# A change to a kernel

A Trainium2 kernel in raw Bass. Each change is traced through the code before it is run; then its result is given, and at the end why.

## The reference

~~~python
import numpy as np
import jax
import jax.numpy as jnp
def _softmax(x, axis=-1):
    return jax.nn.softmax(x, axis=axis)
def _gelu(x):
    return jax.nn.gelu(x, approximate=True)
def _silu(x):
    return jax.nn.silu(x)
def _sigmoid(x):
    return jax.nn.sigmoid(x)
def _layernorm(x, axis=-1, eps=1e-05):
    m = jnp.mean(x, axis=axis, keepdims=True)
    v = jnp.var(x, axis=axis, keepdims=True)
    return (x - m) / jnp.sqrt(v + eps)
def _scatter_add(tgt, idx, src, axis=0):
    return tgt.at[idx].add(src)
def _segment_sum(src, seg, n):
    return jax.ops.segment_sum(src, seg, n)
kernel_name = 'mk_adj_resnorm_d1_adj_r2_c579a3'
def setup_inputs(seed: int=0):
    np.random.seed(seed)
    _w = jnp.asarray
    def _rec_inputs():
        import jax
        import jax.numpy as jnp
        _gk = jax.random.key(seed)
        x = -0.0002928 + 1 * jax.random.normal(jax.random.fold_in(_gk, 1), (4096, 256), jnp.float32)
        _a = jax.random.bernoulli(jax.random.fold_in(_gk, 2), 0.00195312, (4096, 4096))
        _a = jnp.logical_or(_a, jnp.swapaxes(_a, -1, -2))
        _a = jnp.logical_or(_a, jnp.eye(4096, dtype=bool))
        _af = _a.astype(jnp.float32)
        _af = _af * jax.random.uniform(jax.random.fold_in(_gk, 3), (4096, 4096), jnp.float32, 0.05, 5.41998)
        adj = _af
        return (x, adj)
    x, adj = _rec_inputs()
    def _L0_gnn_setup():
        import jax, jax.numpy as jnp
        import numpy as np
        N = 4096
        D = 256
        EPS = 1e-12
        key = jax.random.key(seed)
        k1, k2 = jax.random.split(key)
        cur = jax.random.normal(k1, (N, D), dtype=jnp.float32)
        incidence_m = jax.random.normal(k2, (N, N), dtype=jnp.float32)
        return {'cur': cur, 'incidence_m': incidence_m}
    _L0_gnn_all = _L0_gnn_setup()
    _L0_gnn_in = {k: v for k, v in _L0_gnn_all.items() if k in ()}
    del _L0_gnn_all
    return {'x': x, 'adj': adj}
def reference(x, adj):
    import jax
    import jax.numpy as jnp
    def _L0_gnn_ref(cur, incidence_m):
        import jax, jax.numpy as jnp
        import numpy as np
        N = 4096
        D = 256
        EPS = 1e-12
        mask = incidence_m > 0
        head = jax.lax.stop_gradient(mask.astype(incidence_m.dtype))
        head = head / jnp.maximum(jnp.sqrt(jnp.sum(head * head, axis=-1, keepdims=True)), EPS)
        inc = incidence_m + head
        edge_fea = inc @ cur
        edge_degree = jnp.sum(inc, axis=-1, keepdims=True)
        return edge_fea / edge_degree
    x = _layernorm(x + _L0_gnn_ref(x, adj), axis=-1)
    return x
_drawn_inputs = setup_inputs
def setup_inputs(seed=0):
    import zlib
    import numpy as np
    out = dict(_drawn_inputs(seed))
    spreads = {}
    factors = {}
    for name, (base, spread) in spreads.items():
        noise = np.random.default_rng([zlib.crc32(name.encode()), seed]).standard_normal(out[name].shape)
        drawn = base * np.exp(spread * noise) if base else spread * noise
        out[name] = jnp.asarray(drawn.astype(out[name].dtype))
    for name, factor in factors.items():
        out[name] = (out[name] * factor).astype(out[name].dtype)
    return out
~~~

## The kernel

This version passes the check below.

~~~python
import concourse.bass as bass
from concourse import mybir
from contextlib import ExitStack
def gnn_resnorm_kernel(nc: bass.Bass, x: bass.AP, adj: bass.AP, out: bass.AP):
    fp32 = mybir.dt.float32
    fp32r = mybir.dt.float32r
    bf16 = mybir.dt.bfloat16
    ALU = mybir.AluOpType
    ACT = mybir.ActivationFunctionType
    P = 128
    N, D = x.shape
    TILES = N // P
    SQ = 32
    G = P // SQ
    COLS = N // G
    B = COLS // SQ
    NATIVE = 8
    SPLIT = B - NATIVE
    EPS = 1e-5
    SIGN_SCALE = 2.0 ** 60
    SIGN_BIAS = -2.0 ** -90
    SLOT = 16 * G
    adj_v = adj.rearrange("(t q r) (g c) -> t g r q c", q=G, r=SQ, g=G)
    x_v = x.rearrange("(g b j) d -> g j b d", g=G, j=SQ)
    x_rows = x.rearrange("(t p) d -> t p d", p=P)
    out_rows = out.rearrange("(t p) d -> t p d", p=P)
    ctx = ExitStack()
    with ctx:
        def sb(name, shape, dt):
            return ctx.enter_context(nc.sbuf_tensor(name, shape, dt))
        def pb(name, shape, dt):
            return ctx.enter_context(nc.psum_tensor(name, shape, dt))
        def sem(name):
            return ctx.enter_context(nc.semaphore(name))
        raw = sb("raw", [P, 2, G, COLS], fp32)
        inc = sb("inc", [P, G, COLS], fp32)
        incT = sb("incT", [P, 2, B, G, SQ], fp32)
        inc_hi = sb("inc_hi", [P, 2, SPLIT, G, SQ], fp32r)
        inc_lo = sb("inc_lo", [P, 2, SPLIT, G, SQ], fp32r)
        x_split = sb("x_split", [P, SPLIT, 2, D], fp32r)
        x_native = sb("x_native", [P, NATIVE, D], fp32)
        xres = sb("xres", [P, 2, D], fp32)
        sign_out = sb("sign_out", [P, COLS], bf16)
        sign_sum = sb("sign_sum", [P, 2, G], fp32)
        count = sb("count", [P, 2, G], fp32)
        norm = sb("norm", [P, 2, G], fp32)
        deg_part = sb("deg_part", [P, 2, G], fp32)
        half = sb("half", [P, G], fp32)
        quarter = sb("quarter", [P, 1], fp32)
        minus_half = sb("minus_half", [P, 1], fp32)
        sign_bias = sb("sign_bias", [P, 1], fp32)
        quad_sum = sb("quad_sum", [P, P], fp32)
        own_quarter = sb("own_quarter", [P, G], fp32)
        deg_pick = sb("deg_pick", [P, G], fp32)
        deg = sb("deg", [P, 1], fp32)
        rdeg = sb("rdeg", [P, 1], fp32)
        y_main = sb("y_main", [P, D], fp32)
        y = sb("y", [P, 2, D], fp32)
        stats = sb("stats", [P, 6], fp32)
        stats_seen = sb("stats_seen", [P, 1], fp32)
        mean_var = sb("mean_var", [P, 2, 2], fp32)
        var_eps = sb("var_eps", [P, 2], fp32)
        rstd = sb("rstd", [P, 2], fp32)
        result = sb("result", [P, 2, D], fp32)
        scaled = [pb(f"scaled{i}", [P, COLS], fp32) for i in range(2)]
        edge = [pb(f"edge{i}", [P, 512], fp32) for i in range(2)]
        count_ps = pb("count_ps", [P, 512], fp32)
        deg_ps = pb("deg_ps", [P, 512], fp32)
        raw_in = [[sem(f"raw_in{s}{q}") for q in range(G)] for s in range(2)]
        x_in = [sem(f"x_in{i}") for i in range(3)]
        x_native_in = sem("x_native_in")
        x_hi_ready = sem("x_hi_ready")
        x_hi_act_ready = sem("x_hi_act_ready")
        x_lo_ready = sem("x_lo_ready")
        xres_in = [sem(f"xres_in{s}") for s in range(2)]
        consts_ready = sem("consts_ready")
        const_step = sem("const_step")
        signs_ready = sem("signs_ready")
        count_summed = sem("count_summed")
        count_ready = sem("count_ready")
        norm_ready = sem("norm_ready")
        scaled_ready = sem("scaled_ready")
        inc_ready = sem("inc_ready")
        incT_ready = sem("incT_ready")
        hi_ready = sem("hi_ready")
        hi_pool_ready = sem("hi_pool_ready")
        lo_ready = sem("lo_ready")
        edge_ready = sem("edge_ready")
        deg_summed = sem("deg_summed")
        dve_step = sem("dve_step")
        y_ready = sem("y_ready")
        var_ready = sem("var_ready")
        rstd_ready = sem("rstd_ready")
        result_ready = sem("result_ready")
        stored = [sem(f"stored{s}") for s in range(2)]
        block = ctx.enter_context(nc.Block())
        PAIRS = TILES // 2
        XB = 8
        X_CHUNKS = SPLIT // XB
        ACT_HI = [0, 3]
        POOL_HI = [1, 2]
        STEPS = 5
        def x_stage(c):
            if c < 2:
                half_buf = incT[:, 1, :, :, :].rearrange("p b q j -> p (b q j)")[:, c * XB * D:(c + 1) * XB * D]
            else:
                half_buf = raw[:, 1, 0:2, :].rearrange("p q c -> p (q c)")
            return half_buf.rearrange("p (b d) -> p b d", d=D)
        def x_part(c, h):
            return x_split[:, XB * c:XB * (c + 1), h, :]
        def hi_of(s, q):
            return inc_hi[:, s, :, q, :]
        @block.sync
        def _(sp):
            def load_quarter(t, s, q, reuse):
                if reuse:
                    sp.wait_ge(inc_ready, G * t - 2 * G + q + 1)
                for g in range(G):
                    sp.dma_start(raw[SQ * g:SQ * (g + 1), s, q, :], adj_v[t, g, :, q, :]).then_inc(raw_in[s][q], 16)
            def load_residual(t, s, reuse):
                if reuse:
                    sp.wait_ge(y_ready, t - 1)
                sp.dma_start(xres[:, s, :], x_rows[t]).then_inc(xres_in[s], 16)
            def store(t, s):
                sp.wait_ge(result_ready, t + 1)
                sp.dma_start(out_rows[t], result[:, s, :]).then_inc(stored[s], 16)
            for q in range(G):
                load_quarter(0, 0, q, False)
            for g in range(G):
                sp.dma_start(x_native[SQ * g:SQ * (g + 1), :, :], x_v[g, :, SPLIT:B, :]).then_inc(x_native_in, 16)
            for c in range(X_CHUNKS):
                for g in range(G):
                    sp.dma_start(x_stage(c)[SQ * g:SQ * (g + 1)], x_v[g, :, XB * c:XB * (c + 1), :]).then_inc(x_in[c], 16)
            for q in (2, 3, 0, 1):
                if q == 0:
                    sp.wait_ge(x_lo_ready, X_CHUNKS)
                load_quarter(1, 1, q, False)
            for s in range(2):
                for q in range(G):
                    load_quarter(2 + s, s, q, True)
                load_residual(s, s, False)
            with sp.Fori(2, PAIRS) as u:
                for s in range(2):
                    t = 2 * u + s
                    for q in range(G):
                        load_quarter(t, s, q, True)
                    store(t - 4, s)
                    load_residual(t - 2, s, True)
            for s in range(2):
                store(TILES - 4 + s, s)
                load_residual(TILES - 2 + s, s, True)
            for s in range(2):
                store(TILES - 2 + s, s)
            for s in range(2):
                sp.wait_ge(stored[s], 16 * PAIRS)
        @block.scalar
        def _(act):
            def sign_quarter(t, s, u, q, first=False, reuse=True):
                act.wait_ge(raw_in[s][q], (u + 1) * SLOT)
                if not first:
                    act.wait_ge(signs_ready, G * t + q)
                if q == 0 and reuse:
                    act.wait_ge(count_summed, t - 1)
                nc.scalar.activation(sign_out[:, :], raw[:, s, q, :], ACT.Sign, scale=SIGN_SCALE,
                                     bias=sign_bias[:, 0:1], accum_out=sign_sum[:, s, q:q + 1]).then_inc(signs_ready, 1)
            def scale_quarter(t, s, q, reuse):
                if q == 0:
                    act.wait_ge(norm_ready, t + 1)
                if reuse or q >= 2:
                    act.wait_ge(inc_ready, G * t + q - 1)
                nc.scalar.mul(scaled[q % 2][:, :], raw[:, s, q, :], norm[:, s, q:q + 1]).then_inc(scaled_ready, 1)
            def round_quarter(t, s, q, reuse):
                if reuse:
                    act.wait_ge(edge_ready, t - 1)
                act.wait_ge(incT_ready, G * t + q + 1)
                nc.scalar.copy(hi_of(s, q), incT[:, s, 0:SPLIT, q, :]).then_inc(hi_ready, 1)
            act.wait_ge(consts_ready, 1)
            def tile(t, s, u, reuse_scaled=True, reuse_hi=True, signs1=True, signs2=True):
                if signs1:
                    sign_quarter(t + 1, 1 - s, u + s, 2)
                scale_quarter(t, s, 2, reuse_scaled)
                if signs1:
                    sign_quarter(t + 1, 1 - s, u + s, 3)
                round_quarter(t, s, 0, reuse_hi)
                scale_quarter(t, s, 3, reuse_scaled)
                if signs2:
                    sign_quarter(t + 2, s, u + 1, 0)
                    sign_quarter(t + 2, s, u + 1, 1)
                if signs1:
                    scale_quarter(t + 1, 1 - s, 0, True)
                    scale_quarter(t + 1, 1 - s, 1, True)
                round_quarter(t, s, 3, reuse_hi)
            for q in range(G):
                sign_quarter(0, 0, 0, q, first=(q == 0), reuse=False)
            scale_quarter(0, 0, 0, False)
            scale_quarter(0, 0, 1, False)
            for c in range(2, X_CHUNKS):
                act.wait_ge(x_in[c], SLOT)
                nc.scalar.copy(x_part(c, 0), x_stage(c)).then_inc(x_hi_act_ready, 1)
            sign_quarter(1, 1, 0, 0, reuse=False)
            sign_quarter(1, 1, 0, 1, reuse=False)
            tile(0, 0, 0, reuse_scaled=False, reuse_hi=False)
            tile(1, 1, 0, reuse_hi=False)
            with act.Fori(1, PAIRS - 1) as u:
                tile(2 * u, 0, u)
                tile(2 * u + 1, 1, u)
            tile(TILES - 2, 0, PAIRS - 1, signs2=False)
            tile(TILES - 1, 1, PAIRS - 1, signs1=False, signs2=False)
        @block.gpsimd
        def _(pool):
            nc.gpsimd.memset(quad_sum[:, :], 0.0).then_inc(const_step, 1)
            nc.gpsimd.memset(half[:, :], 0.5)
            nc.gpsimd.memset(minus_half[:, :], -0.5)
            nc.gpsimd.memset(sign_bias[:, :], SIGN_BIAS)
            nc.gpsimd.memset(own_quarter[:, :], 0.0).then_inc(const_step, 1)
            pool.wait_ge(const_step, 2)
            for g in range(G):
                v = quad_sum[:, :].rearrange("p (g j) -> p g j", g=G)
                nc.gpsimd.affine_select(out=v, in_=v, compare_op=ALU.not_equal, fill=0.5, base=-SQ * g,
                                        pattern=[[0, G], [-1, SQ]], channel_multiplier=1).then_inc(const_step, 1)
                pool.wait_ge(const_step, 3 + g)
            for g in range(G):
                last = nc.gpsimd.memset(own_quarter[SQ * g:SQ * (g + 1), g:g + 1], 2.0)
            last.then_inc(consts_ready, 1)
            def norm_of(t, s):
                pool.wait_ge(count_ready, t + 1)
                nc.gpsimd.tensor_tensor(norm[:, s, :], count[:, s, :], half[:, :], ALU.pow).then_inc(norm_ready, 1)
            def rstd_of(t, s):
                pool.wait_ge(var_ready, t + 1)
                nc.gpsimd.tensor_tensor(rstd[:, s:s + 1], var_eps[:, s:s + 1], minus_half[:, :],
                                        ALU.pow).then_inc(rstd_ready, 1)
            def round_quarter(t, s, q, reuse):
                if reuse:
                    pool.wait_ge(edge_ready, t - 1)
                pool.wait_ge(incT_ready, G * t + q + 1)
                nc.gpsimd.tensor_tensor(quarter[:, :], half[:, 0:1], half[:, 0:1], ALU.mult)
                nc.gpsimd.tensor_scalar(hi_of(s, q), incT[:, s, 0:SPLIT, q, :], 1.0, 1.0,
                                        ALU.mult, ALU.mult).then_inc(hi_pool_ready, 1)
            def low_quarter(t, s, q):
                if q in ACT_HI:
                    pool.wait_ge(hi_ready, len(ACT_HI) * t + ACT_HI.index(q) + 1)
                else:
                    pool.wait_ge(hi_pool_ready, len(POOL_HI) * t + POOL_HI.index(q) + 1)
                nc.gpsimd.tensor_tensor(inc_lo[:, s, :, q, :], incT[:, s, 0:SPLIT, q, :], hi_of(s, q).bitcast(fp32),
                                        ALU.subtract).then_inc(lo_ready, 1)
            norm_of(0, 0)
            def tile(t, s, reuse=True, more=True):
                low_quarter(t, s, 0)
                if more:
                    norm_of(t + 1, 1 - s)
                round_quarter(t, s, 1, reuse)
                low_quarter(t, s, 1)
                if reuse:
                    rstd_of(t - 2, s)
                round_quarter(t, s, 2, reuse)
                low_quarter(t, s, 2)
                low_quarter(t, s, 3)
            tile(0, 0, reuse=False)
            tile(1, 1, reuse=False)
            with pool.Fori(1, PAIRS - 1) as u:
                tile(2 * u, 0)
                tile(2 * u + 1, 1)
            tile(TILES - 2, 0)
            tile(TILES - 1, 1, more=False)
            for s in range(2):
                rstd_of(TILES - 2 + s, s)
        @block.vector
        def _(dve):
            def split_x(c):
                if c < 2:
                    dve.wait_ge(x_in[c], SLOT)
                    nc.vector.tensor_copy(x_part(c, 0), x_stage(c)).then_inc(x_hi_ready, 1)
                    dve.wait_ge(x_hi_ready, c + 1)
                else:
                    dve.wait_ge(x_hi_act_ready, c - 1)
                nc.vector.tensor_tensor(x_part(c, 1), x_stage(c), x_part(c, 0).bitcast(fp32),
                                        ALU.subtract).then_inc(x_lo_ready, 1)
            def count_of(t, s):
                dve.wait_ge(count_summed, t + 1)
                nc.vector.tensor_scalar(count[:, s, :], count_ps[:, 0:G], float(N // 2), 1.0,
                                        ALU.add, ALU.max).then_inc(count_ready, 1)
            def inc_quarter(t, s, q, reuse, reuse_deg):
                if reuse:
                    dve.wait_ge(incT_ready, G * t - G + q + 1)
                if reuse_deg and q == 0:
                    dve.wait_ge(deg_summed, t - 1)
                dve.wait_ge(scaled_ready, G * t + q + 1)
                nc.vector.scalar_tensor_tensor(inc[:, q, :], raw[:, s, q, :], 0.0, scaled[q % 2][:, :],
                                               ALU.is_gt, ALU.add,
                                               accum_out=deg_part[:, s, q:q + 1]).then_inc(inc_ready, 1)
            def transpose_quarter(t, s, q, reuse):
                if reuse:
                    dve.wait_ge(edge_ready, t - 1)
                dve.wait_ge(inc_ready, G * t + q + 1)
                nc.vector.transpose(incT[:, s, :, q, :],
                                    inc[:, q, :].rearrange("p (b j) -> p b j", j=SQ)).then_inc(incT_ready, 1)
            def residual(t, s, u):
                def step(ins, k):
                    ins.then_inc(dve_step, 1)
                def after(k):
                    dve.wait_ge(dve_step, STEPS * t + k)
                dve.wait_ge(deg_summed, t + 1)
                step(nc.vector.scalar_tensor_tensor(deg_pick[:, :], deg_ps[:, 0:G], 1.0, own_quarter[:, :],
                                                    ALU.mult, ALU.mult, accum_out=deg[:, :]), 1)
                yield
                after(1)
                step(nc.vector.reciprocal(rdeg[:, :], deg[:, :]), 2)
                yield
                dve.wait_ge(edge_ready, t + 1)
                dve.wait_ge(xres_in[s], 16 * (u + 1))
                after(2)
                step(nc.vector.scalar_tensor_tensor(y_main[:, :], edge[s][:, D:2 * D], rdeg[:, :], xres[:, s, :],
                                                    ALU.mult, ALU.add), 3)
                yield
                after(3)
                nc.vector.scalar_tensor_tensor(y[:, s, :], edge[s][:, 0:D], rdeg[:, :], y_main[:, :],
                                               ALU.mult, ALU.add).then_inc(y_ready, 1)
                yield
                dve.wait_ge(y_ready, t + 1)
                step(nc.vector.bn_stats(stats[:, :], y[:, s, :]), 4)
                yield
                after(4)
                nc.vector.tensor_copy(stats_seen[:, :], stats[:, 0:1])
                step(nc.vector.bn_aggr(mean_var[:, s, :], stats[:, :]), 5)
                yield
                after(5)
                nc.vector.tensor_scalar(var_eps[:, s:s + 1], mean_var[:, s, 1:2], EPS, None,
                                        ALU.add).then_inc(var_ready, 1)
                yield
            def normalise(t, s, u, reuse):
                dve.wait_ge(rstd_ready, t + 1)
                if reuse:
                    dve.wait_ge(stored[s], 16 * u)
                nc.vector.tensor_scalar(result[:, s, :], y[:, s, :], mean_var[:, s, 0:1], rstd[:, s:s + 1],
                                        ALU.subtract, ALU.mult).then_inc(result_ready, 1)
            def tile(t, s, u, reuse=True, before=True, reuse_slot=True, norm_before=True, reuse_result=True,
                     more=True, x_chunks=False):
                steps = residual(t - 2, s, u - 1) if before else iter(())
                inc_quarter(t, s, 0, reuse, before)
                next(steps, None)
                if norm_before:
                    normalise(t - 3, 1 - s, u - 2 + s, reuse_result)
                inc_quarter(t, s, 1, reuse, before)
                next(steps, None)
                if x_chunks:
                    split_x(2)
                transpose_quarter(t, s, 0, reuse_slot)
                next(steps, None)
                inc_quarter(t, s, 2, reuse, before)
                next(steps, None)
                if more:
                    count_of(t + 1, 1 - s)
                transpose_quarter(t, s, 1, reuse_slot)
                next(steps, None)
                inc_quarter(t, s, 3, reuse, before)
                next(steps, None)
                transpose_quarter(t, s, 2, reuse_slot)
                next(steps, None)
                transpose_quarter(t, s, 3, reuse_slot)
            split_x(0)
            split_x(1)
            count_of(0, 0)
            tile(0, 0, 0, reuse=False, before=False, reuse_slot=False, norm_before=False, x_chunks=True)
            tile(1, 1, 0, before=False, reuse_slot=False, norm_before=False)
            tile(2, 0, 1, norm_before=False)
            tile(3, 1, 1, reuse_result=False)
            tile(4, 0, 2, reuse_result=False)
            tile(5, 1, 2)
            with dve.Fori(3, PAIRS - 1) as u:
                tile(2 * u, 0, u)
                tile(2 * u + 1, 1, u)
            tile(TILES - 2, 0, PAIRS - 1)
            tile(TILES - 1, 1, PAIRS - 1, more=False)
            normalise(TILES - 3, 1, PAIRS - 2, True)
            for s in range(2):
                for _ in residual(TILES - 2 + s, s, PAIRS - 1):
                    pass
                normalise(TILES - 2 + s, s, PAIRS - 1, True)
        @block.tensor
        def _(pe):
            def sum_counts(t, s, reuse):
                pe.wait_ge(signs_ready, G * t + G)
                if reuse:
                    pe.wait_ge(count_ready, t)
                nc.tensor.matmul(count_ps[:, 0:G], quad_sum[:, :], sign_sum[:, s, :],
                                 start=True, stop=True).then_inc(count_summed, 1)
            def native_products(t, s, reuse, first):
                pe.wait_ge(incT_ready, G * t + G)
                if reuse:
                    pe.wait_ge(y_ready, t - 1)
                if first:
                    pe.wait_ge(x_native_in, 16 * G)
                for n in range(NATIVE):
                    nc.tensor.matmul(edge[s][:, 0:D], incT[:, s, SPLIT + n, :, :].rearrange("p q j -> p (q j)"),
                                     x_native[:, n, :], start=(n == 0), stop=False)
            def split_products(t, s, b0, b1, first):
                if b0 == 0:
                    pe.wait_ge(lo_ready, G * t + G)
                for b in range(b0, b1):
                    if first and b % XB == 0:
                        pe.wait_ge(x_lo_ready, b // XB + 1)
                    for c0, c1 in ((0, D), (D, 2 * D)) if b == 0 else ((0, 2 * D),):
                        nc.tensor.matmul(edge[s][:, c0:c1], inc_hi[:, s, b, :, :].rearrange("p q j -> p (q j)"),
                                         x_split[:, b, :, :].rearrange("p h d -> p (h d)")[:, c0:c1],
                                         start=False, stop=False)
                    last = nc.tensor.matmul(edge[s][:, D:2 * D], inc_lo[:, s, b, :, :].rearrange("p q j -> p (q j)"),
                                            x_split[:, b, 0, :], start=False, stop=(b == SPLIT - 1))
                if b1 == SPLIT:
                    last.then_inc(edge_ready, 1)
            def sum_degrees(t, s, reuse):
                if reuse:
                    pe.wait_ge(dve_step, STEPS * t - STEPS + 1)
                nc.tensor.matmul(deg_ps[:, 0:G], quad_sum[:, :], deg_part[:, s, :],
                                 start=True, stop=True).then_inc(deg_summed, 1)
            pe.wait_ge(consts_ready, 1)
            sum_counts(0, 0, False)
            sum_counts(1, 1, True)
            COUNTS_AT = 4
            DEGREES_AT = 14
            def tile(t, s, reuse=True, counts=True, first=False):
                native_products(t, s, reuse, first)
                split_products(t, s, 0, COUNTS_AT, first)
                if counts:
                    sum_counts(t + 2, s, True)
                split_products(t, s, COUNTS_AT, DEGREES_AT, first)
                sum_degrees(t, s, not first)
                split_products(t, s, DEGREES_AT, SPLIT, first)
            tile(0, 0, reuse=False, first=True)
            tile(1, 1, reuse=False)
            with pe.Fori(1, PAIRS - 1) as u:
                for s in range(2):
                    tile(2 * u + s, s)
            tile(TILES - 2, 0, counts=False)
            tile(TILES - 1, 1, counts=False)
_INS = ["x", "adj"]
def kernel(**inputs):
    import numpy as _np
    import concourse.bacc as _bacc
    from concourse import mybir as _mybir
    from concourse.bass_utils import run_bass_kernel_spmd as _run
    nc = _bacc.Bacc("TRN2", target_bir_lowering=False, num_devices=1)
    arrays, args = {}, []
    for name in _INS:
        a = _np.ascontiguousarray(inputs[name])
        arrays[f"in_{name}_dram"] = a
        args.append(nc.dram_tensor(f"in_{name}_dram", a.shape, _mybir.dt.from_np(a.dtype), kind="ExternalInput").ap())
    shape = inputs["x"].shape
    args.append(nc.dram_tensor("out_0_dram", shape, _mybir.dt.float32, kind="ExternalOutput").ap())
    gnn_resnorm_kernel(nc, *args)
    r = _run(nc, [arrays], core_ids=[0])
    return r.results[0]["out_0_dram"]
~~~

## The check

Each version is built for the chip and then run in the instruction-level simulator with its race detector on. The run must end, and the outputs must be finite and agree with the reference within bounds. A version can fail by a data race, a semaphore race, a deadlock, NaN or inf, wrong values, a read of memory that it has not written, or a refusal by the build. The simulator fills memory that was never written with NaN and refuses most reads of bytes that still belong to an earlier tile.

## Change 1, to the kernel above

~~~diff
--- before.py
+++ after.py
@@ -39,6 +39,7 @@
         inc_lo = sb("inc_lo", [P, 2, SPLIT, G, SQ], fp32r)
         x_split = sb("x_split", [P, SPLIT, 2, D], fp32r)
         x_native = sb("x_native", [P, NATIVE, D], fp32)
+        x_wait = sb("x_wait", [P, 8, D], fp32)
         xres = sb("xres", [P, 2, D], fp32)
         sign_out = sb("sign_out", [P, COLS], bf16)
         sign_sum = sb("sign_sum", [P, 2, G], fp32)
@@ -66,11 +67,12 @@
         edge = [pb(f"edge{i}", [P, 512], fp32) for i in range(2)]
         count_ps = pb("count_ps", [P, 512], fp32)
         deg_ps = pb("deg_ps", [P, 512], fp32)
-        raw_in = [[sem(f"raw_in{s}{q}") for q in range(G)] for s in range(2)]
-        x_in = [sem(f"x_in{i}") for i in range(3)]
+        raw_in = [[sem(f"raw_in{s}{h}") for h in range(2)] for s in range(2)]
+        x_in = [sem(f"x_in{i}") for i in range(2)]
         x_native_in = sem("x_native_in")
         x_hi_ready = sem("x_hi_ready")
-        x_hi_act_ready = sem("x_hi_act_ready")
+        x_hi_pool_ready = sem("x_hi_pool_ready")
+        x_lo_pool_ready = sem("x_lo_pool_ready")
         x_lo_ready = sem("x_lo_ready")
         xres_in = [sem(f"xres_in{s}") for s in range(2)]
         consts_ready = sem("consts_ready")
@@ -104,7 +106,7 @@
             if c < 2:
                 half_buf = incT[:, 1, :, :, :].rearrange("p b q j -> p (b q j)")[:, c * XB * D:(c + 1) * XB * D]
             else:
-                half_buf = raw[:, 1, 0:2, :].rearrange("p q c -> p (q c)")
+                return x_wait[:, :, :]
             return half_buf.rearrange("p (b d) -> p b d", d=D)
         def x_part(c, h):
             return x_split[:, XB * c:XB * (c + 1), h, :]
@@ -112,11 +114,12 @@
             return inc_hi[:, s, :, q, :]
         @block.sync
         def _(sp):
-            def load_quarter(t, s, q, reuse):
-                if reuse:
-                    sp.wait_ge(inc_ready, G * t - 2 * G + q + 1)
+            def load_half(t, s, h, reuse):
+                if reuse:
+                    sp.wait_ge(inc_ready, G * t - 2 * G + 2 * h + 2)
                 for g in range(G):
-                    sp.dma_start(raw[SQ * g:SQ * (g + 1), s, q, :], adj_v[t, g, :, q, :]).then_inc(raw_in[s][q], 16)
+                    sp.dma_start(raw[SQ * g:SQ * (g + 1), s, 2 * h:2 * h + 2, :],
+                                 adj_v[t, g, :, 2 * h:2 * h + 2, :]).then_inc(raw_in[s][h], 16)
             def load_residual(t, s, reuse):
                 if reuse:
                     sp.wait_ge(y_ready, t - 1)
@@ -124,26 +127,26 @@
             def store(t, s):
                 sp.wait_ge(result_ready, t + 1)
                 sp.dma_start(out_rows[t], result[:, s, :]).then_inc(stored[s], 16)
-            for q in range(G):
-                load_quarter(0, 0, q, False)
+            for h in range(2):
+                load_half(0, 0, h, False)
+            for g in range(G):
+                sp.dma_start(incT[SQ * g:SQ * (g + 1), 1, :, :, :].rearrange("p b q j -> p (b q j)"),
+                             x_v[g, :, 0:2 * XB, :]).then_inc(x_in[0], 16)
             for g in range(G):
                 sp.dma_start(x_native[SQ * g:SQ * (g + 1), :, :], x_v[g, :, SPLIT:B, :]).then_inc(x_native_in, 16)
-            for c in range(X_CHUNKS):
-                for g in range(G):
-                    sp.dma_start(x_stage(c)[SQ * g:SQ * (g + 1)], x_v[g, :, XB * c:XB * (c + 1), :]).then_inc(x_in[c], 16)
-            for q in (2, 3, 0, 1):
-                if q == 0:
-                    sp.wait_ge(x_lo_ready, X_CHUNKS)
-                load_quarter(1, 1, q, False)
-            for s in range(2):
-                for q in range(G):
-                    load_quarter(2 + s, s, q, True)
+            for h in range(2):
+                load_half(1, 1, h, False)
+            for g in range(G):
+                sp.dma_start(x_wait[SQ * g:SQ * (g + 1), :, :], x_v[g, :, 2 * XB:SPLIT, :]).then_inc(x_in[1], 16)
+            for s in range(2):
+                for h in range(2):
+                    load_half(2 + s, s, h, True)
                 load_residual(s, s, False)
             with sp.Fori(2, PAIRS) as u:
                 for s in range(2):
                     t = 2 * u + s
-                    for q in range(G):
-                        load_quarter(t, s, q, True)
+                    for h in range(2):
+                        load_half(t, s, h, True)
                     store(t - 4, s)
                     load_residual(t - 2, s, True)
             for s in range(2):
@@ -156,7 +159,7 @@
         @block.scalar
         def _(act):
             def sign_quarter(t, s, u, q, first=False, reuse=True):
-                act.wait_ge(raw_in[s][q], (u + 1) * SLOT)
+                act.wait_ge(raw_in[s][q // 2], (u + 1) * SLOT)
                 if not first:
                     act.wait_ge(signs_ready, G * t + q)
                 if q == 0 and reuse:
@@ -192,14 +195,23 @@
                 round_quarter(t, s, 3, reuse_hi)
             for q in range(G):
                 sign_quarter(0, 0, 0, q, first=(q == 0), reuse=False)
+            def split_x_hi(c):
+                act.wait_ge(x_in[c // 2], SLOT)
+                nc.scalar.copy(x_part(c, 0), x_stage(c)).then_inc(x_hi_ready, 1)
             scale_quarter(0, 0, 0, False)
             scale_quarter(0, 0, 1, False)
-            for c in range(2, X_CHUNKS):
-                act.wait_ge(x_in[c], SLOT)
-                nc.scalar.copy(x_part(c, 0), x_stage(c)).then_inc(x_hi_act_ready, 1)
-            sign_quarter(1, 1, 0, 0, reuse=False)
-            sign_quarter(1, 1, 0, 1, reuse=False)
-            tile(0, 0, 0, reuse_scaled=False, reuse_hi=False)
+            split_x_hi(1)
+            scale_quarter(0, 0, 2, False)
+            scale_quarter(0, 0, 3, False)
+            round_quarter(0, 0, 0, False)
+            for q in range(G):
+                sign_quarter(1, 1, 0, q, reuse=False)
+            round_quarter(0, 0, 3, False)
+            scale_quarter(1, 1, 0, True)
+            scale_quarter(1, 1, 1, True)
+            split_x_hi(2)
+            sign_quarter(2, 0, 1, 0)
+            sign_quarter(2, 0, 1, 1)
             tile(1, 1, 0, reuse_hi=False)
             with act.Fori(1, PAIRS - 1) as u:
                 tile(2 * u, 0, u)
@@ -244,9 +256,14 @@
                 nc.gpsimd.tensor_tensor(inc_lo[:, s, :, q, :], incT[:, s, 0:SPLIT, q, :], hi_of(s, q).bitcast(fp32),
                                         ALU.subtract).then_inc(lo_ready, 1)
             norm_of(0, 0)
+            pool.wait_ge(x_in[0], SLOT)
+            nc.gpsimd.tensor_scalar(x_part(0, 0), x_stage(0), 1.0, 1.0, ALU.mult, ALU.mult).then_inc(x_hi_pool_ready, 1)
+            pool.wait_ge(x_hi_pool_ready, 1)
+            nc.gpsimd.tensor_tensor(x_part(0, 1), x_stage(0), x_part(0, 0).bitcast(fp32),
+                                    ALU.subtract).then_inc(x_lo_pool_ready, 1)
             def tile(t, s, reuse=True, more=True):
                 low_quarter(t, s, 0)
-                if more:
+                if more and reuse:
                     norm_of(t + 1, 1 - s)
                 round_quarter(t, s, 1, reuse)
                 low_quarter(t, s, 1)
@@ -255,6 +272,8 @@
                 round_quarter(t, s, 2, reuse)
                 low_quarter(t, s, 2)
                 low_quarter(t, s, 3)
+                if not reuse:
+                    norm_of(t + 1, 1 - s)
             tile(0, 0, reuse=False)
             tile(1, 1, reuse=False)
             with pool.Fori(1, PAIRS - 1) as u:
@@ -266,13 +285,8 @@
                 rstd_of(TILES - 2 + s, s)
         @block.vector
         def _(dve):
-            def split_x(c):
-                if c < 2:
-                    dve.wait_ge(x_in[c], SLOT)
-                    nc.vector.tensor_copy(x_part(c, 0), x_stage(c)).then_inc(x_hi_ready, 1)
-                    dve.wait_ge(x_hi_ready, c + 1)
-                else:
-                    dve.wait_ge(x_hi_act_ready, c - 1)
+            def split_x_lo(c):
+                dve.wait_ge(x_hi_ready, c)
                 nc.vector.tensor_tensor(x_part(c, 1), x_stage(c), x_part(c, 0).bitcast(fp32),
                                         ALU.subtract).then_inc(x_lo_ready, 1)
             def count_of(t, s):
@@ -334,7 +348,7 @@
                 nc.vector.tensor_scalar(result[:, s, :], y[:, s, :], mean_var[:, s, 0:1], rstd[:, s:s + 1],
                                         ALU.subtract, ALU.mult).then_inc(result_ready, 1)
             def tile(t, s, u, reuse=True, before=True, reuse_slot=True, norm_before=True, reuse_result=True,
-                     more=True, x_chunks=False):
+                     more=True, x_chunk=None):
                 steps = residual(t - 2, s, u - 1) if before else iter(())
                 inc_quarter(t, s, 0, reuse, before)
                 next(steps, None)
@@ -342,26 +356,28 @@
                     normalise(t - 3, 1 - s, u - 2 + s, reuse_result)
                 inc_quarter(t, s, 1, reuse, before)
                 next(steps, None)
-                if x_chunks:
-                    split_x(2)
+                if x_chunk == 2:
+                    split_x_lo(2)
+                    dve.wait_ge(x_lo_pool_ready, 1)
                 transpose_quarter(t, s, 0, reuse_slot)
                 next(steps, None)
                 inc_quarter(t, s, 2, reuse, before)
                 next(steps, None)
-                if more:
+                transpose_quarter(t, s, 1, reuse_slot)
+                if more and x_chunk != 1:
                     count_of(t + 1, 1 - s)
-                transpose_quarter(t, s, 1, reuse_slot)
                 next(steps, None)
                 inc_quarter(t, s, 3, reuse, before)
                 next(steps, None)
                 transpose_quarter(t, s, 2, reuse_slot)
                 next(steps, None)
                 transpose_quarter(t, s, 3, reuse_slot)
-            split_x(0)
-            split_x(1)
+                if x_chunk == 1:
+                    split_x_lo(1)
+                    count_of(t + 1, 1 - s)
             count_of(0, 0)
-            tile(0, 0, 0, reuse=False, before=False, reuse_slot=False, norm_before=False, x_chunks=True)
-            tile(1, 1, 0, before=False, reuse_slot=False, norm_before=False)
+            tile(0, 0, 0, reuse=False, before=False, reuse_slot=False, norm_before=False, x_chunk=1)
+            tile(1, 1, 0, before=False, reuse_slot=False, norm_before=False, x_chunk=2)
             tile(2, 0, 1, norm_before=False)
             tile(3, 1, 1, reuse_result=False)
             tile(4, 0, 2, reuse_result=False)
@@ -398,7 +414,10 @@
                     pe.wait_ge(lo_ready, G * t + G)
                 for b in range(b0, b1):
                     if first and b % XB == 0:
-                        pe.wait_ge(x_lo_ready, b // XB + 1)
+                        if b == 0:
+                            pe.wait_ge(x_lo_pool_ready, 1)
+                        else:
+                            pe.wait_ge(x_lo_ready, b // XB)
                     for c0, c1 in ((0, D), (D, 2 * D)) if b == 0 else ((0, 2 * D),):
                         nc.tensor.matmul(edge[s][:, c0:c1], inc_hi[:, s, b, :, :].rearrange("p q j -> p (q j)"),
                                          x_split[:, b, :, :].rearrange("p h d -> p (h d)")[:, c0:c1],
~~~

### Trace

1. The hunks in order.
 - `x_wait` added, [128, 8, 256] fp32 in SBUF.
 - `raw_in` becomes two semaphores per slot, `x_in` two in all. `x_hi_act_ready` goes; `x_hi_pool_ready` and `x_lo_pool_ready` arrive.
 - `x_stage(2)` moves from `raw[:, 1, 0:2]` to `x_wait`.
 - Sync: half loads replace quarter loads; x chunks 0 and 1 arrive in one group into `incT` slot 1, chunk 2 into `x_wait`; the `x_lo_ready` wait before tile 1's load goes.
 - Scalar: sign waits use `q // 2`; tile 0 is unrolled by hand with `split_x_hi(1)` and `split_x_hi(2)`.
 - GpSimd: chunk 0 is split here; `norm_of` moves to the end of tiles with `reuse=False`.
 - Vector: `split_x_lo`, `x_chunk`, and a moved `count_of`.
 - Tensor: new waits for the x chunks.

2. Space. Large buffers: raw 32768, inc 16384, incT 32768, inc_hi and inc_lo 49152, x_split 49152, x_native 8192, x_wait 8192, giving 196608. The rest (xres, sign_out, y_main, y, result, quad_sum, small ones) is about 9984, so 206592 bytes in all. The Trainium skill's SBUF page puts usable space near 208 KiB, or 212992 bytes. About 6400 bytes remain, and PSUM is untouched. Closed.

3. Half loads. `raw[SQ * g:SQ * (g + 1), s, 2 * h:2 * h + 2, :]` is [32, 2, 1024], and `adj_v[t, g, :, 2 * h:2 * h + 2, :]` has the same shape. Four DMAs of 16 give 64 per tile, which is SLOT. For t=2, h=0 the wait is `inc_ready` ≥ 8-8+0+2 = 2; for h=1 it is 4; for t=31, h=1 it is 120. Each is the count after both quarters of the old half are consumed by the Vector engine, which itself follows scale and sign. Only one group per semaphore is in flight, so `(u + 1) * SLOT` is unambiguous. Closed.

4. The joint x load writes `incT[..., 1, ...]` flattened to [32, 4096] from `x_v[g, :, 0:2 * XB, :]`, [32, 16, 256]. Element counts agree (4096 per partition) and the flat order is b then d, which is what `x_stage(0)` and `x_stage(1)` read. The ranks differ; whether the builder demands equal ranks is not shown by the printed lines. This stays a small open risk.

5. Who reads `incT` slot 1 before tile 1's transpose overwrites it? GpSimd reads chunk 0 twice and then raises `x_lo_pool_ready`; Scalar reads chunk 1 and raises `x_hi_ready` to 1; Vector reads chunk 1 in `split_x_lo(1)` after `dve.wait_ge(x_hi_ready, c)`. In tile 1 the Vector engine executes `dve.wait_ge(x_lo_pool_ready, 1)` ahead of `transpose_quarter(1, 1, 0)`. Scalar's read is covered by the `x_hi_ready` wait, Vector's own by the `inc_ready` ≥ 5 wait in `transpose_quarter(1, 1, 0)`, whose increment is on a Vector instruction after `split_x_lo(1)`. Closed by those lines.

6. Chunk consumers on Tensor. b=0 waits `x_lo_pool_ready` ≥ 1; b=8 waits `x_lo_ready` ≥ 1, from `split_x_lo(1)`; b=16 waits ≥ 2, from `split_x_lo(2)`. Each low part follows its high part. `x_in[c // 2]` gives `x_in[0]` for chunk 1 and `x_in[1]` for chunk 2, each reaching 64. Closed.

7. New GpSimd operands: `x_part(0, 0)`, `x_stage(0)` are SBUF, and the rounding form (`tensor_scalar` with two multiplies into fp32r) is the one used on `inc_hi`. A wait on `x_hi_pool_ready` separates the write from the bitcast read. GpSimd touches no PSUM. Legal by access.

8. Startup for tile 0 by hand. Scalar: signs 0..3, then scale 0 and 1 after `norm_ready` ≥ 1. GpSimd runs `norm_of(0, 0)` first, so that is met. `split_x_hi(1)` needs only the DMA. Scale 2 needs `inc_ready` ≥ 1, scale 3 needs 2: Vector's first two quarters supply them. `round_quarter(0, 0, 0)` gives `hi_ready` = 1; signs of tile 1 follow; `round_quarter(0, 0, 3)` needs `incT_ready` ≥ 4 and gives `hi_ready` = 2.

9. GpSimd in tile 0: `low_quarter` 0 needs `hi_ready` ≥ 1, quarters 1 and 2 are its own, quarter 3 needs `hi_ready` ≥ 2. Then `norm_of(1, 1)` needs `count_ready` ≥ 2. Vector does `count_of(1, 1)` after `split_x_lo(1)`, with `count_summed` ≥ 2 from Tensor after `signs_ready` ≥ 8. All are met, so `norm_ready` becomes 2. Scalar's unrolled tile 0 places round 3 before `scale_quarter(1, 1, 0, True)`, which waits for `norm_ready` ≥ 2, so the late `norm_of` agrees with it there.

10. Does tile 1 agree too? GpSimd's `tile(1, 1, reuse=False)` also has `reuse` false. `if more and reuse:` skips the early norm, and `if not reuse: norm_of(t + 1, 1 - s)` puts `norm_of(2, 0)` after `low_quarter(1, 1, 3)`. That call waits `hi_ready` ≥ 2*1 + 1 + 1 = 4.

11. Scalar's increments of `hi_ready` are round(0,0), round(0,3), round(1,0), round(1,3): the fourth is `round_quarter(1, 1, 3)`. Tile 1 on Scalar is not unrolled; it is `tile(1, 1, 0, reuse_hi=False)` with `signs1` true. Its order is sign(2,2), scale(1,2), sign(2,3), round(1,0), scale(1,3), sign(3,0), sign(3,1), scale(2,0), scale(2,1), round(1,3).

12. `scale_quarter(2, 0, 0, True)` executes `act.wait_ge(norm_ready, t + 1)`, that is `norm_ready` ≥ 3. Increments of `norm_ready` come only from GpSimd: `norm_of(0, 0)`, `norm_of(1, 1)`, `norm_of(2, 0)`. The third is behind `low_quarter(1, 1, 3)`.

13. So Scalar waits at scale(2,0) for `norm_ready` = 3, with round(1,3) behind that wait in its own program. GpSimd waits at `low_quarter(1, 1, 3)` for `hi_ready` = 4, with norm_of(2) behind it. Could another engine raise either semaphore? `hi_ready` is raised only in Scalar's `round_quarter`; GpSimd's version raises `hi_pool_ready`. Neither can proceed. In the old code the norm sat after `low_quarter(t, s, 0)`, needing only `hi_ready` = 3, from round(1,0), which precedes scale(2,0).

14. Remaining places. Vector's tile 1 does `count_of(2, 0)` after its second transpose; sign(2,3) and Tensor's `sum_counts(2, 0)` precede the stuck point, so this is met. `split_x_lo(2)` gets `x_hi_ready` = 2 before sign(2,0). `sign_sum` and `count_ps` reuse still have their waits. No unordered access was found in the prefix before the stop.

15. Weighing. The cycle between Scalar's scale(2,0) and GpSimd's `low_quarter(1, 1, 3)` holds on every schedule, since both are fixed program order. The rank difference in the x DMA is the only earlier possibility, and it rests on an unseen builder rule. The forecast is a hang during tile 1, with no output row stored.

Verdict before the run: it deadlocks (chance of passing: 3 in 100).

### Result

The version deadlocked.

~~~text
DeadlockException: Deadlock detected!
simulate(): machine quiescent with 27 timeline(s) still parked — deadlock:
  core 0 I-1300: parked on SemWait { wait: SyncWait { sync_type: semaphore, id: 124, ant_name: Some("lo_ready"), wait_mode: sem_ge_imm, wait_value: Some(8), wait_reg: None }, receive_overhead_ns: 29 }
  core 0 I-1666: parked on SemWait { wait: SyncWait { sync_type: semaphore, id: 120, ant_name: Some("inc_ready"), wait_mode: sem_ge_reg, wait_value: None, wait_reg: Some("SP_tmp_111") }, receive_overhead_ns: 0 }
  core 0 I-328: parked on SemWait { wait: SyncWait { sync_type: semaphore, id: 118, ant_name: Some("norm_ready"), wait_mode: sem_ge_imm, wait_value: Some(3), wait_reg: None }, receive_overhead_ns: 4 }
  core 0 I-543: parked on SemWait { wait: SyncWait { sync_type: semaphore, id: 122, ant_name: Some("hi_ready"), wait_mode: sem_ge_imm, wait_value: Some(4), wait_reg: None }, receive_overhead_ns: 35 }
[cut]
~~~

## Trying a fix

Step 13 found this fault: I-328 waits for `norm_ready` 3 and I-543 for `hi_ready` 4. I-1300's `lo_ready` 8 is downstream. `if not reuse:` also catches tile 1; tile 1 needs its norm early, while hand-ordered tile 0 may keep the late one.

~~~diff
--- before.py
+++ after.py
@@ -264,5 +264,5 @@
             def tile(t, s, reuse=True, more=True):
                 low_quarter(t, s, 0)
-                if more and reuse:
+                if more and (reuse or s == 1):
                     norm_of(t + 1, 1 - s)
                 round_quarter(t, s, 1, reuse)
@@ -273,5 +273,5 @@
                 low_quarter(t, s, 2)
                 low_quarter(t, s, 3)
-                if not reuse:
+                if not reuse and s == 0:
                     norm_of(t + 1, 1 - s)
             tile(0, 0, reuse=False)
~~~

In tile 1, `norm_of(2, 0)` now follows only `hi_ready` 3 and `count_ready` 3. The latter needs `signs_ready` 12 and `split_x_lo(2)`, whose Scalar work precedes scale(2,0). Each tile still gets one norm, and later tiles keep the early order. Space is unchanged. The remaining risk is a race in the new startup or the moved `count_of` that the deadlock hid; the retraced waits show none, so a pass is likely. Chance of passing: 91 in 100.

The patched version passed the check.

The pass confirms that confining the late norm to tile 0 removes the deadlock and that the check finds no further fault behind it; the patched version was not run on a chip. The patch cures the fault. It gives up only the late norm in tile 1, and the rest of the change stays, tile 0's late norm included. Both hunks ran together, so neither is proven alone. The printed code shows no other place to mend.

## Why change 1 failed

The deciding rule comes from the code: each engine runs its waits in program order, and no other line raises either semaphore, so two waits with each other's increment behind them never end. Before the change `norm_of` came right after `low_quarter(t, s, 0)`, behind a rounding that Scalar does ahead of its wait for the norm. A chip would hang too.

The trace in hindsight. Steps 10 to 13 decided it and hold, and so do the recounts: 206592 bytes, and `inc_ready` 2, 4 and 120.

Step 4 left one doubt, resting on an unseen builder rule: whether the x DMA's differing ranks are allowed. The result settles it, since the kernel was built and simulated, and the patched version keeps that DMA unchanged. The fit of the buffers in step 2 is settled the same way.

To carry over. When waits or increments are reordered on one engine, check them against the partner engine's program order in every tile that the change touches. Where a flag selects the new order, list every call for which that flag holds.
